# A change to a kernel

A Trainium2 kernel in Tile. Each change is traced through the code before it is run; then its result is given, and at the end why.

## The inputs

The reference program's inputs, by name, type and shape:

~~~text
x: float32 [8, 100, 1024]
ctx_2048: float32 [8, 722, 1024]
L0_attn_Wq: float32 [1024, 1024]
L0_attn_Wk: float32 [1024, 1024]
L0_attn_Wv: float32 [1024, 2048]
L0_attn_Wg: float32 [1024, 2048]
L0_attn_Wo: float32 [2048, 1024]
L0_attn_g_norm_weight: float32 [256]
L0_xattn_wq: float32 [1024, 2048]
L0_xattn_wk: float32 [1024, 512]
L0_xattn_wv: float32 [1024, 512]
L0_xattn_wo: float32 [2048, 1024]
L0_xattn_wk_ctx: float32 [1024, 512]
L0_xattn_wv_ctx: float32 [1024, 512]
L0_xattn_q_norm_w: float32 [128]
L0_xattn_k_norm_w: float32 [128]
L0_ffn_w_gate: float32 [4096, 1024]
L0_ffn_w_up: float32 [4096, 1024]
L0_ffn_w_down: float32 [1024, 4096]
~~~

## The kernel

This version passes the check below.

~~~python
import math
import concourse.bass as bass
import concourse.tile as tile
from concourse import bass_isa, mybir
from concourse.masks import make_identity
from concourse._compat import with_exitstack
F32 = mybir.dt.float32
FR = mybir.dt.float32r
AF = mybir.ActivationFunctionType
ALU = mybir.AluOpType
PSUM = bass.MemoryType.PSUM
DRAM = bass.MemoryType.DRAM
RED = bass_isa.ReduceOp
P = 128
B, T, D = 8, 100, 1024
NB = 4
N = NB * T
KT = D // P
QT = KT // 2
SC, SH = 722, 362
SN = [SH, SC - SH]
NC = 7
ORDER = (6, 5, 0, 1, 2, 3, 4)
C5 = SC - 5 * P
R6 = SC + T - 6 * P
T6 = T - R6
N6 = 4 * R6
NH1 = 8
NKV = 4
NHID = 32
GRP = 4
UNITS = NHID // 2
NE = 6
LAST = 3
CUT = 4 * T
NEG = -1.0e30
LN_EXP = "natural_log_exp_and_others"
@with_exitstack
def decoder_layer(ctx, tc, xT, cT, w1, wo1, w2, wo2, wc, w3, wd, gw, qw, kw, trig, dec, mask, out):
    nc = tc.nc
    def sbuf(name, bufs, side=None):
        return tc.tile_pool(name=name, bufs=bufs, side=side, reuse_waits="tile")
    cp = ctx.enter_context(sbuf("const", 1))
    wp = ctx.enter_context(sbuf("wp", 1))
    dr = ctx.enter_context(tc.tile_pool(name="dr", bufs=1, space=DRAM))
    ps = ctx.enter_context(tc.tile_pool(name="ps", bufs=1, space=PSUM))
    banks = {"a": 3, "s": 4, "v": 1}
    def bank(tag):
        return ps.tile([P, 512], F32, tag=tag, name=tag, bufs=banks[tag])
    def f32(ap):
        return ap.bitcast(F32)
    def bt(ap):
        return ap.rearrange("p (b t) -> p b t", b=NB)
    def split(dst, src):
        split2(dst[:, 0], dst[:, 1], src)
    def split2(hi, lo, src):
        nc.scalar.copy(hi, src)
        nc.vector.tensor_tensor(lo, src, f32(hi), ALU.subtract)
    def load_w(src):
        st = wp.tile([P, KT * P], F32, tag="wst", name="wst", bufs=3)
        nc.sync.dma_start(out=st, in_=src)
        w = wp.tile([P, 2, KT * P], FR, tag="w", name="w", bufs=4)
        split(w, st)
        return w
    def load_ws(i):
        w = wp.tile([P, 2, KT * P], FR, tag="w", name="w", bufs=4)
        nc.sync.dma_start(out=f32(w), in_=f32(wcd[i]))
        return w
    def mm3(acc, lh, ll, rh, rl, start, stop):
        nc.tensor.matmul(acc, lh, rh, start=start, stop=False)
        nc.tensor.matmul(acc, lh, rl, start=False, stop=False)
        nc.tensor.matmul(acc, ll, rh, start=False, stop=stop)
    def mmw(acc, w, k, rh, rl, start, stop):
        c = slice(k * P, (k + 1) * P)
        mm3(acc, w[:, 0, c], w[:, 1, c], rh, rl, start, stop)
    turn = [0]
    def acc_tag():
        turn[0] += 1
        return "aaasss"[turn[0] % 6]
    def proj(w, z, n=N, tag="a"):
        acc = bank(tag)[:, :n]
        for k in range(KT):
            t = z[k // QT]
            mmw(acc, w, k, t[:, 0, k % QT, :n], t[:, 1, k % QT, :n], k == 0, k == KT - 1)
        return acc
    def ln_exp():
        tc.keep_in_program_order(nc.scalar.preload_act_table_set(LN_EXP))
    def inv_root(pool, ss, eps, n=N):
        r = pool.tile([P, n], F32, tag="r0", name="r0")
        nc.scalar.activation(r, ss, AF.Ln, bias=eps)
        nc.scalar.activation(r, r, AF.Exp, scale=-0.5)
        q = pool.tile([P, n], F32, tag="r1", name="r1")
        nc.scalar.activation(q, r, AF.Square)
        nc.vector.scalar_tensor_tensor(q, ss, eps, q, ALU.add, ALU.mult)
        nc.vector.scalar_tensor_tensor(q, q, 3.0, r, ALU.subtract, ALU.mult)
        return q
    def all_red(pool, x, tag, op=RED.add):
        y = pool.tile([P, N], F32, tag=tag, name=tag)
        nc.gpsimd.partition_all_reduce(y, x, P, op)
        return y
    def rope(pool, acc, cosw, sinw, tag="t1"):
        t1 = pool.tile([P, N], F32, tag=tag, name=tag)
        t2 = pool.tile([P, N], F32, tag="t2", name="t2")
        a = bt(acc)
        h = P // 2
        nc.vector.tensor_tensor(bt(t1), a, cosw[:, None, :].to_broadcast([P, NB, T]), ALU.mult)
        nc.vector.tensor_tensor(bt(t2[0:h]), a[h:P], sinw[h:P, None, :].to_broadcast([h, NB, T]), ALU.mult)
        nc.vector.tensor_tensor(bt(t2[h:P]), a[0:h], sinw[0:h, None, :].to_broadcast([h, NB, T]), ALU.mult)
        nc.vector.tensor_tensor(t1, t1, t2, ALU.add)
        return t1
    def tokens_first(pool, acc):
        vt = pool.tile([P, N], F32, tag="vt", name="vt", bufs=1)
        nc.scalar.copy(vt, acc)
        tr = bank("s")
        for b in range(NB):
            nc.tensor.transpose(tr[0:T, b * P:(b + 1) * P], vt[:, b * T:(b + 1) * T], ident)
        return tr[0:T]
    o1d = dr.tile([NH1, P, 2, 2, 2, N], FR, name="o1d")
    qd = dr.tile([NKV, 4, P, B, 2, T], FR, name="qd")
    kd = dr.tile([NKV, P, B, 2, T], FR, name="kd")
    vd = dr.tile([NKV, T, B, 2, P], FR, name="vd")
    o2d = dr.tile([B, P, NKV, 4, 2, T], FR, name="o2d")
    zd = dr.tile([2, P, KT, N], F32, name="zd")
    zd2 = dr.tile([2, P, KT, N], F32, name="zd2")
    wcd = dr.tile([2 * NKV, P, 2, KT * P], FR, name="wcd")
    bigpool = sbuf("big", 2 * KT // QT)
    bp = bigpool.__enter__()
    def big(shape):
        return bp.tile(shape, FR, tag="big", name="big")
    ident = cp.tile([P, P], F32, name="ident")
    make_identity(nc, ident)
    onem = cp.tile([P, P], F32, name="onem")
    nc.vector.memset(onem, 1.0 / D)
    onem7 = cp.tile([P, P], F32, name="onem7")
    nc.vector.memset(onem7, 1.0 / (D - P))
    def const(v, name):
        t = cp.tile([P, 1], F32, name=name)
        nc.vector.memset(t, v)
        return t
    eps_ln = const(1e-5, "eps_ln")
    eps_o = const(256e-5, "eps_o")
    eps_k = const(128e-6, "eps_k")
    rks = []
    for i in range(2):
        rk = cp.tile([P, 6], F32, name=f"rk{i}")
        nc.vector.memset(rk, 1.0)
        rks.append(rk)
    msk = cp.tile([P, 2, T], F32, name="msk")
    wts = cp.tile([P, 4], F32, name="wts")
    gws = cp.tile([P, 2], F32, name="gws")
    kws = cp.tile([P, 1], F32, name="kws")
    tq = cp.tile([P, 2, T], F32, name="tq")
    tk = cp.tile([P, 2, T], F32, name="tk")
    def load_constants(p):
        trg = p.tile([P, 4, T], F32, name="trg", bufs=1)
        dcy = p.tile([T, NH1, T], F32, name="dcy", bufs=1)
        nc.sync.dma_start(out=trg, in_=trig)
        nc.sync.dma_start(out=dcy, in_=dec)
        nc.sync.dma_start(out=msk, in_=mask)
        nc.sync.dma_start(out=wts[:, 0:2], in_=gw)
        nc.sync.dma_start(out=wts[:, 2:3], in_=qw)
        nc.sync.dma_start(out=wts[:, 3:4], in_=kw)
        nc.vector.tensor_scalar(gws, wts[:, 0:2], -8.0, None, ALU.mult)
        nc.vector.tensor_scalar(kws, wts[:, 3:4], -0.5 * math.sqrt(P), None, ALU.mult)
        nc.vector.tensor_scalar(tq, trg[:, 2:4], wts[:, 2:3], None, ALU.mult)
        nc.vector.tensor_scalar(tk, trg[:, 2:4], wts[:, 3:4], None, ALU.mult)
        return trg, dcy
    def out_proj(half, w, load_o, res, yp, ybufs, p, make_z, dst, after=None):
        og = load_o(half)
        y = yp.tile([P, KT, N], F32, tag="y", name="y", bufs=ybufs)
        s1 = p.tile([P, N], F32, tag="s1", name="s1", bufs=2)
        first = 4 if half == 0 else 1
        for ms in [range(first)] + [[m] for m in range(first, KT)]:
            accs = [bank(("aaasaaaa", "sssaaass")[half][m])[:, :N] for m in ms]
            for c in range(2):
                for m, acc in zip(ms, accs):
                    wt = load_w(w[m, c])
                    for k in range(KT):
                        kt = c * KT + k
                        rh, rl = og(kt)
                        a = acc if len(rh.shape) == 2 else bt(acc)
                        mmw(a, wt, k, rh, rl, kt == 0, kt == 2 * KT - 1)
            for m, acc in zip(ms, accs):
                rs = yp.tile([P, N], F32, tag="rs", name="rs", bufs=2)
                nc.sync.dma_start(out=rs, in_=res[half, :, m])
                if half == 1 and m == KT - 1:
                    early = norm_early(y, s1, onem7, p, KT - 1)
                    nc.vector.tensor_tensor(rs, rs, early[0], ALU.subtract)
                nc.vector.tensor_tensor(y[:, m], acc, rs, ALU.add)
                if half == 0 or m < KT - 1:
                    add_up(s1, y, m)
        z = make_z(half)
        if half == 0:
            norm(y, s1, p, lambda m: dst[half, :, m], z)
        else:
            norm_late(y, early, p, KT - 1, lambda m: dst[half, :, m], z)
        if after is not None:
            after(half, y)
        return z
    def add_up(s1, y, m):
        if m > 0:
            nc.vector.tensor_tensor(s1, y[:, 0] if m == 1 else s1, y[:, m], ALU.add)
    def squares(y, p, ms):
        s2 = None
        for m in ms:
            sq = p.tile([P, y.shape[2]], F32, tag="sq", name="sq", bufs=2)
            nc.scalar.activation(sq, y[:, m], AF.Square)
            if s2 is None:
                s2 = sq
            else:
                s3 = p.tile([P, y.shape[2]], F32, tag="s2", name="s2", bufs=2)
                nc.vector.tensor_tensor(s3, s2, sq, ALU.add)
                s2 = s3
        return s2
    def scaled(y, r, dst, z=None):
        for m in range(KT):
            nc.vector.scalar_tensor_tensor(y[:, m], y[:, m], -0.5, r, ALU.mult, ALU.mult)
            if z is not None:
                split(z[m // QT][:, :, m % QT], y[:, m])
            nc.sync.dma_start(out=dst(m), in_=y[:, m])
    def norm(y, s1, p, dst, z=None):
        n = y.shape[2]
        mean = bank("s")[:, :n]
        nc.tensor.matmul(mean, onem, s1, start=True, stop=True)
        for m in range(KT):
            nc.vector.tensor_tensor(y[:, m], y[:, m], mean, ALU.subtract)
        var = bank("v")[:, :n]
        nc.tensor.matmul(var, onem, squares(y, p, range(KT)), start=True, stop=True)
        vs = p.tile([P, n], F32, tag="vs", name="vs")
        nc.scalar.copy(vs, var)
        r = inv_root(p, vs, eps_ln, n)
        scaled(y, r, dst, z)
    def norm_early(y, s1, ones, p, ne):
        n = y.shape[2]
        mean = bank("s")[:, :n]
        nc.tensor.matmul(mean, ones, s1, start=True, stop=True)
        for m in range(ne):
            nc.vector.tensor_tensor(y[:, m], y[:, m], mean, ALU.subtract)
        var = bank("v")[:, :n]
        nc.tensor.matmul(var, onem, squares(y, p, range(ne)), start=True, stop=False)
        return mean, var
    def norm_late(y, early, p, ne, dst, z=None):
        n = y.shape[2]
        late = range(ne, KT)
        delta = bank("s")[:, :n]
        for m in late:
            nc.tensor.matmul(delta, onem, y[:, m], start=m == ne, stop=m == KT - 1)
        for m in late:
            nc.tensor.matmul(early[1], onem, squares(y, p, [m]), start=False, stop=m == KT - 1)
        vs = p.tile([P, n], F32, tag="vs", name="vs")
        nc.scalar.activation(vs, delta, AF.Square)
        nc.vector.tensor_tensor(vs, early[1], vs, ALU.subtract)
        r = inv_root(p, vs, eps_ln, n)
        for m in range(KT):
            nc.vector.tensor_tensor(y[:, m], y[:, m], delta, ALU.subtract)
        scaled(y, r, dst, z)
    with sbuf("l1", 2) as p:
        x = []
        for half in range(2):
            z = [big([P, 2, QT, N]) for _ in range(2)]
            if half == 0:
                w0 = load_w(w1[0, 0])
            for k in range(0, KT, 2):
                xs = p.tile([P, 2, N], F32, tag="xs", name="xs", bufs=4)
                nc.sync.dma_start(out=xs, in_=xT[half, :, k:k + 2])
                for i in range(2):
                    split(z[k // QT][:, :, k % QT + i], xs[:, i])
            if half == 0:
                trg, dcy = load_constants(p)
            x.append(z)
        for h in range(NH1):
            qk = [[None, None], [None, None]]
            for i in range(2):
                w = w0 if h == 0 and i == 0 else load_w(w1[h, i])
                for half in range(2):
                    t = rope(p, proj(w, x[half]), trg[:, 2 * i], trg[:, 2 * i + 1], f"qk{i}")
                    qk[i][half] = t
            v = [[None, None], [None, None]]
            for blk in range(2):
                w = load_w(w1[h, 2 + blk])
                for half in range(2):
                    tr = tokens_first(p, proj(w, x[half]))
                    vv = p.tile([T, NB * P], F32, tag=f"v{blk}", name="vv")
                    nc.scalar.copy(vv, tr)
                    v[half][blk] = vv
            oo, sq = [[None, None], [None, None]], [[None, None], [None, None]]
            for half in range(2):
                q, k = qk[0][half], qk[1][half]
                pf = p.tile([T, NB, T], F32, tag="pf", name="pf")
                s = bt(bank("v")[0:T, :N])
                for b in range(NB):
                    e = slice(b * T, (b + 1) * T)
                    nc.tensor.matmul(s[:, b], k[:, e], q[:, e], start=True, stop=True)
                nc.vector.tensor_tensor(pf, s, dcy[:, h, None, :].to_broadcast([T, NB, T]), ALU.mult)
                for blk in range(2):
                    vv = v[half][blk]
                    ot = p.tile([P, N], F32, tag=f"ot{blk}", name="ot")
                    o = bank("s")[:, :N]
                    for b in range(NB):
                        nc.tensor.matmul(bt(o)[:, b], vv[:, b * P:(b + 1) * P], pf[:, b], start=True, stop=True)
                    nc.scalar.copy(ot, o)
                    s_ = p.tile([P, N], F32, tag=f"sq{blk}", name="sq")
                    nc.scalar.activation(s_, ot, AF.Square)
                    oo[half][blk] = ot
                    sq[half][blk] = s_
                nc.vector.tensor_tensor(sq[half][0], sq[half][0], sq[half][1], ALU.add)
            w = load_w(wc[h])
            nc.sync.dma_start(out=f32(wcd[h]), in_=f32(w))
            wg = [load_w(w1[h, 4 + blk]) for blk in range(2)]
            g = [[None, None], [None, None]]
            for half in range(2):
                for blk in range(2):
                    gs = p.tile([P, N], F32, tag=f"g{blk}", name="gs")
                    nc.scalar.activation(gs, proj(wg[blk], x[half]), AF.Silu)
                    g[half][blk] = gs
            ln_exp()
            for half in range(2):
                r = inv_root(p, all_red(p, sq[half][0], "ss"), eps_o)
                for blk in range(2):
                    t = oo[half][blk]
                    nc.vector.scalar_tensor_tensor(t, t, gws[:, blk:blk + 1], r, ALU.mult, ALU.mult)
                    nc.vector.tensor_tensor(t, t, g[half][blk], ALU.mult)
                    of = p.tile([P, 2, N], FR, tag="of", name="of")
                    split(of, t)
                    nc.sync.dma_start(out=f32(o1d[h, :, half, blk]), in_=f32(of))
    def load_o1(half):
        t = [big([P, 2, 2, 2, N]) for _ in range(4)]
        for h in range(NH1):
            nc.sync.dma_start(out=f32(t[h // 2][:, h % 2]), in_=f32(o1d[h, :, half]))
        return lambda k: (t[k // 4][:, k // 2 % 2, k % 2, 0], t[k // 4][:, k // 2 % 2, k % 2, 1])
    z1pool = sbuf("z1", 4)
    z1p = z1pool.__enter__()
    with sbuf("ln1", 1) as p:
        z1 = [out_proj(half, wo1, load_o1, xT, p, 2, p, lambda _: [z1p.tile([P, 2, QT, N], FR, tag="z", name="z")
                                                                 for _ in range(2)], zd) for half in range(2)]
    kapool = sbuf("ka", 2, "right")
    ka = kapool.__enter__()
    with sbuf("l2", 2) as p:
        for kv in range(NKV):
            for i0, i1 in ((0, 4), (4, 6)) if kv == 0 else ((0, 2), (2, 4), (4, 6)):
                ws = [load_w(w2[kv, i]) for i in range(i0, i1)]
                for half in range(2):
                    bs = slice(half * NB, (half + 1) * NB)
                    for i in range(i0, i1):
                        acc = proj(ws[i - i0], z1[half], tag=acc_tag())
                        if i == 5:
                            tr = tokens_first(p, acc).rearrange("p (b d) -> p b d", b=NB)
                            vs = p.tile([T, NB, 2, P], FR, tag="vs", name="vs", bufs=1)
                            split2(vs[:, :, 0], vs[:, :, 1], tr)
                            nc.sync.dma_start(out=f32(vd[kv, :, bs]), in_=f32(vs))
                            continue
                        sq = p.tile([P, N], F32, tag="sq", name="sq")
                        nc.scalar.activation(sq, acc, AF.Square)
                        ss = all_red(p, sq, "ss")
                        tb = tq if i < 4 else tk
                        t = rope(p, acc, tb[:, 0], tb[:, 1])
                        r = inv_root(p, ss, eps_k)
                        nc.vector.scalar_tensor_tensor(
                            t, t, -0.5 if i < 4 else -0.5 * math.sqrt(P), r, ALU.mult, ALU.mult)
                        d = p.tile([P, NB, 2, T], FR, tag="d", name="d", bufs=3)
                        split2(d[:, :, 0], d[:, :, 1], bt(t))
                        nc.sync.dma_start(out=f32(qd[kv, i, :, bs] if i < 4 else kd[kv, :, bs]), in_=f32(d))
    z1pool.__exit__(None, None, None)
    y2pool = sbuf("y2", 1)
    y2p = y2pool.__enter__()
    with sbuf("cx", 2) as p, sbuf("c1", 1) as p1:
        for b in range(B):
            cz = []
            for hf in range(2):
                n = SN[hf]
                z = [big([P, 2, QT, SH]) for _ in range(2)]
                for k in range(0, KT, 2):
                    cs = wp.tile([P, KT * P], F32, tag="wst", name="cs", bufs=3)
                    cs = cs[:, :2 * n].rearrange("p (k n) -> p k n", k=2)
                    nc.sync.dma_start(out=cs, in_=cT[b, :, k:k + 2, hf * SH:hf * SH + n])
                    split(z[k // QT][:, :, k % QT:k % QT + 2, :n], cs)
                cz.append(z)
            for kv in range(NKV):
                kall = ka.tile([P, 2, SC + T], FR, tag="kall", name="kall")
                nc.sync.dma_start(out=f32(kall[:, :, SC:]), in_=f32(kd[kv, :, b]))
                vall = p.tile([P, NC, 2, P], FR, tag="vall", name="vall")
                nc.sync.dma_start(out=f32(vall[C5:P, 5]), in_=f32(vd[kv, 0:P - C5, b]))
                nc.sync.dma_start(out=f32(vall[0:R6, 6]), in_=f32(vd[kv, P - C5:T, b]))
                q = p.tile([P, 4, 2, T], FR, tag="q", name="q")
                nc.sync.dma_start(out=f32(q).rearrange("p h l t -> p h (l t)"),
                                  in_=f32(qd[kv, :, :, b]).rearrange("h p l t -> p h (l t)"))
                wk, wv = load_ws(2 * kv), load_ws(2 * kv + 1)
                sq = ka.tile([P, SC], F32, tag="ksq", name="ksq", bufs=1)
                ss = ka.tile([P, 6 * P], F32, tag="kss", name="kss", bufs=1)
                nc.gpsimd.memset(ss[:, SC:], 1.0)
                for hf in range(2):
                    n, at = SN[hf], slice(hf * SH, hf * SH + SN[hf])
                    acc = proj(wk, cz[hf], n)
                    nc.scalar.activation(sq[:, at], acc, AF.Square)
                    nc.gpsimd.partition_all_reduce(ss[:, at], sq[:, at], P, RED.add)
                    nc.scalar.activation(kall[:, 0, at], acc, AF.Copy, scale=kws)
                    nc.vector.scalar_tensor_tensor(kall[:, 1, at], acc, kws, f32(kall[:, 0, at]), ALU.mult, ALU.subtract)
                vt = p.tile([P, SC], F32, bufs=1, tag="cvt", name="cvt")
                for hf in range(2):
                    nc.scalar.copy(vt[:, hf * SH:hf * SH + SN[hf]], proj(wv, cz[hf], SN[hf]))
                for c0, c1, rows in ((0, 3, P), (3, 5, P), (5, 6, C5)):
                    tr = bank("s")
                    for c in range(c0, c1):
                        nc.tensor.transpose(tr[0:rows, (c - c0) * P:(c - c0 + 1) * P], vt[:, c * P:c * P + rows], ident)
                    src = tr[0:rows, 0:(c1 - c0) * P].rearrange("p (c d) -> p c d", d=P)
                    split2(vall[0:rows, c0:c1, 0], vall[0:rows, c0:c1, 1], src)
                row = dr.tile([6, P], F32, tag="row", name="row", bufs=2)
                nc.sync.dma_start(out=row.rearrange("c p -> (c p)")[None, :], in_=ss[0:1])
                rr = p.tile([P, 6], F32, tag="rr", name="rr")
                with nc.allow_non_contiguous_dma("a row turned into a column"):
                    nc.sync.dma_start(out=rr, in_=row.rearrange("c p -> p c"))
                r0 = p.tile([P, 6], F32, tag="rr0", name="rr0")
                nc.scalar.activation(r0, rr, AF.Ln, bias=eps_k)
                nc.scalar.activation(r0, r0, AF.Exp, scale=-0.5)
                r1 = p.tile([P, 6], F32, tag="rr1", name="rr1")
                nc.vector.tensor_tensor(r1, r0, r0, ALU.mult)
                nc.vector.scalar_tensor_tensor(r1, rr, eps_k, r1, ALU.add, ALU.mult)
                rk = rks[kv % 2]
                nc.vector.scalar_tensor_tensor(rk[:, 0:5], r1[:, 0:5], 3.0, r0[:, 0:5], ALU.subtract, ALU.mult)
                nc.vector.scalar_tensor_tensor(rk[0:C5, 5:6], r1[0:C5, 5:6], 3.0, r0[0:C5, 5:6], ALU.subtract, ALU.mult)
                s = p1.tile([P, NC, N], F32, tag="s", name="s")
                mx = p.tile([P, N], F32, tag="mx", name="mx")
                def part(ap, c):
                    ap = bt(ap)
                    return ap[0:R6, :, T6:] if c == 6 else ap
                for j, c in enumerate(ORDER):
                    rows, n, t0 = (R6, N6, T6) if c == 6 else (P, N, 0)
                    sp = bank("s")[0:rows, :n]
                    kh, kl = (kall[:, i, c * P:c * P + rows] for i in range(2))
                    mm3(bt(sp), kh, kl, q[:, :, 0, t0:], q[:, :, 1, t0:], True, True)
                    sc = s[0:rows, j, :n]
                    if c >= 5:
                        nc.vector.scalar_tensor_tensor(
                            bt(sc), bt(sp), rk[:, 5:6] if c == 5 else 1.0,
                            msk[0:rows, c - 5, None, t0:].to_broadcast([rows, 4, T - t0]), ALU.mult, ALU.add)
                    else:
                        nc.scalar.activation(sc, sp, AF.Copy, scale=rk[:, c:c + 1])
                        nc.vector.tensor_tensor(mx, s[:, 1] if j == 2 else mx, sc, ALU.max)
                    if j == 2:
                        m6 = part(mx, 6)
                        nc.vector.tensor_tensor(m6, m6, bt(s[0:R6, 0, :N6]), ALU.max)
                mb = all_red(p, mx, "mb", RED.max)
                ph = p1.tile([P, NC, N], FR, tag="ph", name="ph")
                pl = p1.tile([P, NC, N], FR, tag="pl", name="pl")
                sm = p.tile([P, N], F32, tag="mx", name="sm")
                for j0, j1 in ((0, 1), (1, 3), (3, 5), (5, 7)):
                    if j0 == 0:
                        e = s[0:R6, 0, :N6]
                        nc.vector.tensor_tensor(bt(e), bt(e), part(mb, 6), ALU.subtract)
                        hl = ph[0:R6, 0, :N6], pl[0:R6, 0, :N6]
                    else:
                        e = s[:, j0:j1]
                        nc.vector.tensor_tensor(e, e, mb[:, None, :].to_broadcast([P, j1 - j0, N]), ALU.subtract)
                        hl = ph[:, j0:j1], pl[:, j0:j1]
                    nc.scalar.activation(e, e, AF.Exp)
                    split2(*hl, e)
                    for j in range(max(j0, 2), j1):
                        nc.vector.tensor_tensor(sm, s[:, 1] if j == 2 else sm, s[:, j], ALU.add)
                    if j0 == 1:
                        s6 = part(sm, 6)
                        nc.vector.tensor_tensor(s6, s6, bt(s[0:R6, 0, :N6]), ALU.add)
                sb = all_red(p, sm, "mb")
                ov = bank("v")[:, :N]
                for j in (1, 0, 2, 3, 4, 5, 6):
                    c = ORDER[j]
                    rows, n = (R6, N6) if c == 6 else (P, N)
                    o = bt(ov)[:, :, T6:] if c == 6 else bt(ov)
                    mm3(o, vall[0:rows, c, 0], vall[0:rows, c, 1], bt(ph[0:rows, j, :n]), bt(pl[0:rows, j, :n]),
                        j == 1, j == NC - 1)
                r = p.tile([P, N], F32, bufs=1, tag="r0", name="r0")
                nc.scalar.activation(r, sb, AF.Ln)
                nc.scalar.activation(r, r, AF.Exp, scale=-1.0)
                nc.vector.tensor_tensor(sb, sb, r, ALU.mult)
                nc.vector.scalar_tensor_tensor(r, sb, 2.0, r, ALU.subtract, ALU.mult)
                of = p.tile([P, N], F32, bufs=1, tag="ofs", name="ofs")
                nc.vector.scalar_tensor_tensor(of, ov, -1.0, r, ALU.mult, ALU.mult)
                oh = p.tile([P, 4, 2, T], FR, bufs=1, tag="oh", name="oh")
                split2(oh[:, :, 0], oh[:, :, 1], bt(of))
                nc.sync.dma_start(out=f32(o2d[b, :, kv]), in_=f32(oh))
    def load_o2(half):
        t = [big([P, NB, 4, 2, T]) for _ in range(NKV)]
        for g in range(NKV):
            nc.sync.dma_start(
                out=f32(t[g]).rearrange("p b h l t -> p b (h l t)"),
                in_=f32(o2d[half * NB:(half + 1) * NB, :, g]).rearrange("b p h l t -> p b (h l t)"))
        return lambda k: (t[k // 4][:, :, k % 4, 0], t[k // 4][:, :, k % 4, 1])
    kapool.__exit__(None, None, None)
    fp = ctx.enter_context(sbuf("fp", 1, "right"))
    z2pool = sbuf("z2", 1, "right")
    z2p = z2pool.__enter__()
    zb, ys = {}, []
    def z_tile(name):
        return z2p.tile([P, 2, QT, N], FR, tag=name, name=name)
    def temp(bufs=8):
        return fp.tile([P, N], F32, tag="s", name="s", bufs=bufs)
    zz = fp.tile([P, 2, 2, QT, N], FR, tag="y2", name="zz")
    def make_z2(half):
        if half == 0:
            return [z_tile("b11"), zz[:, 0]]
        return [zz[:, 1], z_tile("b22")]
    def mix(dst, pairs):
        for j, (a, b, op) in enumerate(pairs):
            if not isinstance(a, bass.AP):
                rs = y2p.tile([P, N], F32, tag="rs", name="rs", bufs=2)
                nc.sync.dma_start(out=rs, in_=zd2[0, :, a])
                a = rs
            t = y2p.tile([P, N], F32, tag="mix", name="mix")
            nc.vector.tensor_tensor(t, a, b, op)
            split(dst[:, :, j], t)
    def after2(half, y):
        ys.append(y)
        if half == 0:
            zb["b21-b11"] = z_tile("b21-b11")
            mix(zb["b21-b11"], [(y[:, QT + j], y[:, j], ALU.subtract) for j in range(QT)])
    def mix_all(y):
        js = range(QT)
        for name, pairs in (("b11+b22", [(j, y[:, QT + j], ALU.add) for j in js]),
                            ("b12-b22", [(y[:, j], y[:, QT + j], ALU.subtract) for j in js]),
                            ("b21+b22", [(QT + j, y[:, QT + j], ALU.add) for j in js]),
                            ("b11+b12", [(j, y[:, j], ALU.add) for j in js])):
            zb[name] = big([P, 2, QT, N])
            mix(zb[name], pairs)
    with sbuf("lnp2", 1) as p:
        z2 = [out_proj(half, wo2, load_o2, zd, y2p, 1, p, make_z2, zd2, after2) for half in range(2)]
    zb["b11"], zb["b22"] = z2[0][0], z2[1][1]
    ring = [0]
    def next_bank():
        ring[0] += 1
        return bank("aaassssv"[ring[0] % 8])[:, :N]
    H = QT * P
    def load_raw(src):
        st = wp.tile([P, KT * P], F32, tag="wst", name="wst", bufs=3)
        nc.sync.dma_start(out=st, in_=src)
        return st
    def w_pair(*ops):
        w = wp.tile([P, 2, KT * P], FR, tag="w", name="w", bufs=4)
        for c, (x, y, op, keep) in enumerate(ops):
            t = x
            if y is not None:
                t = fp.tile([P, H], F32, tag="as", name="as") if keep else x
                nc.vector.tensor_tensor(t, x, y, op)
            e = slice(c * H, (c + 1) * H)
            split2(w[:, 0, e], w[:, 1, e], t)
        return w
    def first_pair(i, part, r1=None):
        r1 = load_raw(w3[i + 1, part]) if r1 is None else r1
        a21, a22 = r1[:, :H], r1[:, H:]
        return w_pair((a21, a22, ALU.add, True), (a22, None, None, True))
    def seven(i, part, t0=None):
        r0, r1 = load_raw(w3[i, part]), load_raw(w3[i + 1, part])
        a11, a12, a21, a22 = r0[:, :H], r0[:, H:], r1[:, :H], r1[:, H:]
        t0 = first_pair(i, part, r1) if t0 is None else t0
        t1 = w_pair((a11, a22, ALU.add, True), (a11, None, None, True))
        t2 = w_pair((a12, a22, ALU.subtract, True), (a21, a11, ALU.subtract, False))
        t3 = w_pair((a11, a12, ALU.add, False))
        def prod(w, c, z):
            acc = next_bank()
            for k in range(QT):
                e = slice(c * H + k * P, c * H + (k + 1) * P)
                mm3(acc, w[:, 0, e], w[:, 1, e], zb[z][:, 0, k], zb[z][:, 1, k], k == 0, k == QT - 1)
            return acc
        def copied(acc):
            t = temp()
            nc.scalar.copy(t, acc)
            return t
        def add(t, x, y, op=ALU.add):
            nc.vector.tensor_tensor(t, x, y, op)
        s2 = copied(prod(t0, 0, "b11"))
        s4 = copied(prod(t0, 1, "b21-b11"))
        add(s2, s2, s4)
        s1 = copied(prod(t1, 0, "b11+b22"))
        add(s1, s1, s4)
        add(s4, s1, s2, ALU.subtract)
        s3 = copied(prod(t1, 1, "b12-b22"))
        add(s4, s4, s3)
        add(s1, s1, prod(t2, 0, "b21+b22"))
        add(s4, s4, prod(t2, 1, "b11+b12"))
        m5 = prod(t3, 0, "b22")
        add(s1, s1, m5, ALU.subtract)
        add(s3, s3, m5)
        return s1, s3, s2, s4
    ws = [[load_w(w3[i, part]) for part in range(2)] for i in range(2)]
    gs = []
    for half in range(2):
        for i in range(2):
            ag, au = (proj(w, z2[half], tag=acc_tag()) for w in ws[i])
            t = temp()
            nc.scalar.activation(t, ag, AF.Silu)
            nc.vector.tensor_tensor(t, t, au, ALU.mult)
            gs.append(t)
    t0s = [first_pair(2, part) for part in range(2)]
    mix_all(ys[1])
    y2pool.__exit__(None, None, None)
    with sbuf("ff", 1) as p:
        def new_hid():
            return [p.tile([P, 2, 2 * N], FR, tag="hd", name="hd", bufs=4) for _ in range(2)]
        def gate(i, t0=None):
            g = seven(i, 0, t0)
            for t in g:
                nc.scalar.activation(t, t, AF.Silu)
            return g
        def hidden(i, g, t0=None, make=new_hid):
            u = seven(i, 1, t0)
            hid = make()
            for n, (a, b) in enumerate(zip(g, u)):
                nc.vector.tensor_tensor(a, a, b, ALU.mult)
                split(hid[n // 2][:, :, n % 2 * N:(n % 2 + 1) * N], a)
            return hid
        def load_wd(u, mq):
            return load_w(wd[u, mq])
        def into_y2(ws, hid, m, a, e):
            acc = bank(acc_tag())[:, :e - a]
            for k, h in enumerate(hid):
                mmw(acc, ws[k // 2], m % QT * 2 + k % 2, h[:, 0, a:e], h[:, 1, a:e], k == 0, k == len(hid) - 1)
            nc.vector.tensor_tensor(y2[:, m, a:e], y2[:, m, a:e], acc, ALU.add)
        def down(units, hid):
            for mq in range(2):
                ws = [load_wd(u, mq) for u in units]
                for m in range(mq * QT, (mq + 1) * QT):
                    for half in range(2):
                        into_y2(ws, hid, m, half * N, (half + 1) * N)
        hid = new_hid()
        for n, t in enumerate(gs):
            split(hid[n % 2][:, :, n // 2 * N:(n // 2 + 1) * N], t)
        y2 = fp.tile([P, KT, 2 * N], F32, tag="y2", name="y2")
        for half in range(2):
            nc.sync.dma_start(out=y2[:, :, half * N:(half + 1) * N], in_=zd2[half])
        g = gate(2, t0s[0])
        hid += hidden(2, g, t0s[1])
        units = [0, 1]
        for u in range(2, UNITS - 1):
            g = gate(2 * u)
            if len(units) == 2 or u == UNITS - LAST + 1:
                down(units, hid)
                units, hid = [], []
            hid += hidden(2 * u, g)
            units.append(u)
        def last_hid():
            z2pool.__exit__(None, None, None)
            lp = ctx.enter_context(sbuf("last", 1, "right"))
            return [lp.tile([P, 2, 2 * N], FR, tag=f"hd{i}", name="hd") for i in range(2)]
        g = gate(2 * UNITS - 2)
        hid += hidden(2 * UNITS - 2, g, make=last_hid)
        units.append(UNITS - 1)
        ln_exp()
        ws = [[load_wd(u, mq) for u in units] for mq in range(2)]
        with sbuf("ln3", 2, "right") as lnp:
            ones6 = lnp.tile([P, P], F32, tag="ones6", name="ones6", bufs=1)
            nc.vector.memset(ones6, 1.0 / (NE * P))
            for a, e in ((0, CUT), (CUT, 2 * N)):
                s1 = lnp.tile([P, e - a], F32, tag="s1", name="s1", bufs=2)
                y = y2[:, :, a:e]
                for m in range(KT):
                    if a > 0 and m >= NE:
                        if m == NE:
                            early = norm_early(y, s1, ones6, lnp, NE)
                        nc.vector.tensor_tensor(y[:, m], y[:, m], early[0], ALU.subtract)
                    into_y2(ws[m // QT], hid, m, a, e)
                    if a == 0 or m < NE:
                        add_up(s1, y, m)
                if a == 0:
                    norm(y, s1, lnp, lambda m: out[:, m, a:e])
                else:
                    norm_late(y, early, lnp, NE, lambda m: out[:, m, a:e])
    bigpool.__exit__(None, None, None)
def _chunks(w, n):
    import numpy as np
    K, M = w.shape
    a = w.reshape(K // (n * P), n, P, M // P, P)
    return np.ascontiguousarray(a.transpose(3, 0, 2, 1, 4)).reshape(M // P, K // (n * P), P, n * P)
def _constants():
    import numpy as np
    inv = 1.0 / 10000.0 ** (np.arange(0, P, 2, dtype=np.float32) / np.float32(P))
    fr = np.arange(T, dtype=np.float32)[:, None] * inv.astype(np.float32)[None, :]
    cos, sin = np.cos(fr).T, np.sin(fr).T
    c = np.concatenate([cos, cos], 0)
    s = np.concatenate([sin, -sin], 0)
    sc = np.float32(P ** -0.5)
    trig = np.stack([c * sc, s * sc, c, s], 1).astype(np.float32)
    gamma = 1.0 - np.exp2(-5.0 - np.arange(NH1, dtype=np.float64))
    i = np.arange(T)
    diff = i[None, :] - i[:, None]
    d = np.where(diff[None] >= 0, np.exp2(np.log2(gamma)[:, None, None] * np.maximum(diff, 0)[None]), 0.0)
    dec = np.ascontiguousarray(d.transpose(1, 0, 2)).astype(np.float32)
    own = np.where(diff < 0, np.float32(NEG), np.float32(0.0)).astype(np.float32)
    mask = np.zeros((P, 2, T), np.float32)
    mask[C5:, 0] = own[:P - C5]
    mask[:R6, 1] = own[P - C5:]
    return trig, dec, mask
def kernel(**inputs):
    import numpy as np
    import concourse.bacc as bacc
    from concourse.bass_utils import run_bass_kernel_spmd as run
    a = {k: np.asarray(v) for k, v in inputs.items()}
    xT = a["x"].reshape(2, N, KT, P).transpose(0, 3, 2, 1)
    cT = a["ctx_2048"].reshape(B, SC, KT, P).transpose(0, 3, 2, 1)
    q, k, v, g = (_chunks(a["L0_attn_W" + c], KT)[:, 0] for c in "qkvg")
    w1 = np.concatenate([q[:, None], k[:, None], v.reshape(NH1, 2, P, -1), g.reshape(NH1, 2, P, -1)], 1)
    wo1 = _chunks(a["L0_attn_Wo"], KT)
    q, k, v = (_chunks(a["L0_xattn_w" + c], KT)[:, 0] for c in "qkv")
    w2 = np.concatenate([q.reshape(NKV, 4, P, -1), k[:, None], v[:, None]], 1)
    wo2 = _chunks(a["L0_xattn_wo"], KT)
    k, v = (_chunks(a["L0_xattn_w%s_ctx" % c], KT)[:, 0] for c in "kv")
    wc = np.stack([k, v], 1).reshape(2 * NKV, P, -1)
    g, u = (_chunks(a["L0_ffn_w_" + c].T, KT)[:, 0] for c in ("gate", "up"))
    w3 = np.stack([g, u], 1)
    wd = _chunks(a["L0_ffn_w_down"].T, 2).reshape(2, QT, UNITS, P, 2 * P).transpose(2, 0, 3, 1, 4)
    wd = wd.reshape(UNITS, 2, P, KT * P)
    gw = a["L0_attn_g_norm_weight"].reshape(2, P).T
    qw = a["L0_xattn_q_norm_w"].reshape(P, 1)
    kw = a["L0_xattn_k_norm_w"].reshape(P, 1)
    trig, dec, mask = _constants()
    ins = dict(xT=xT, cT=cT, w1=w1, wo1=wo1, w2=w2, wo2=wo2, wc=wc, w3=w3, wd=wd, gw=gw, qw=qw, kw=kw,
               trig=trig, dec=dec, mask=mask)
    nc = bacc.Bacc("TRN2", target_bir_lowering=False, num_devices=1)
    arrays, args = {}, []
    for name, arr in ins.items():
        arr = np.ascontiguousarray(arr)
        arrays["in_" + name] = arr
        args.append(nc.dram_tensor("in_" + name, arr.shape, mybir.dt.from_np(arr.dtype), kind="ExternalInput").ap())
    args.append(nc.dram_tensor("out_y", (P, KT, 2 * N), F32, kind="ExternalOutput").ap())
    with tile.TileContext(nc, schedule_with_timeline_sim=True) as tc:
        decoder_layer(tc, *args)
    r = run(nc, [arrays], core_ids=[0])
    y = np.asarray(r.results[0]["out_y"])
    return np.ascontiguousarray(y.reshape(P, KT, B, T).transpose(2, 3, 1, 0)).reshape(B, T, D)
~~~

## The check

Each version is built for the chip and then run in the instruction-level simulator with its race detector on. The run must end, and the outputs must be finite and agree with the reference within bounds. A version can fail by a data race, a semaphore race, a deadlock, NaN or inf, wrong values, a read of memory that it has not written, or a refusal by the build. The simulator fills memory that was never written with NaN and refuses most reads of bytes that still belong to an earlier tile. Tile gives a tile its slot at its first write; tiles of one tag take their slots in the order in which the code first writes them, while other ready work may be reordered; a deadlock over slots is found when the kernel is built.

## Change 1, to the kernel above

~~~diff
--- before.py
+++ after.py
@@ -630,7 +630,7 @@
         units = [0, 1]
         for u in range(2, UNITS - 1):
             g = gate(2 * u)
-            if len(units) == 2 or u == UNITS - LAST + 1:
+            if len(units) == 2 or u == UNITS - LAST:
                 down(units, hid)
                 units, hid = [], []
             hid += hidden(2 * u, g)
~~~

### Trace

1. The diff has one hunk. In the unit loop the flush test changes from `u == UNITS - LAST + 1` to `u == UNITS - LAST`. With UNITS = 16 and LAST = 3 the literal moves from 14 to 13. It touches the grouping in `units` and `hid`, and so the "hd" tiles (4 slots), the weight tiles of tag "w" (4 slots), the staging tag "wst" (3 slots) and the tail's `ws`.

2. The loop `for u in range(2, UNITS - 1)` runs u = 2..14, run here by hand. At u = 2 `units` is [0, 1], so `down` runs and `units` becomes [2]. At u = 3 the length is 1 and 3 is not 13, so `units` becomes [2, 3]. Even u flushes and odd u fills in the same way. At u = 12 units [10, 11] are flushed and `units` becomes [12]. Old code: u = 13 gives [12, 13], u = 14 flushes by length, leaving [14], and the tail holds [14, 15]. The old literal 14 coincided with a flush that the length already caused.

3. New code: at u = 13 the length is 1 but the second test holds, so `down([12], hid)` runs with two hidden tiles. `units` becomes [13]. At u = 14 the length is 1 and 14 is not 13, so there is no flush and `units` becomes [13, 14]. After the loop `units.append(UNITS - 1)` gives [13, 14, 15].

4. Does every unit still reach y2 once? Unit 12 goes through `down`, and 13, 14 and 15 through the tail. In `into_y2`, `ws[k // 2]` with six hidden tiles gives k // 2 = 0, 1, 2, matching three weights. The sum is complete, so the arithmetic holds.

5. Do the "hd" slots suffice? Unit 12's two tiles have their last reads in `down` at u = 13. Units 13 and 14 take two each, four in all, matching `bufs=4`. Unit 15 uses `last_hid`, which takes two tiles from the pool "last" under tags hd0 and hd1. That closes.

6. Do the "w" slots suffice in the tail? `ws = [[load_wd(u, mq) for u in units] for mq in range(2)]` now makes 2 x 3 = 6 tiles of tag "w"; it used to make 4. `load_w` says `wp.tile([P, 2, KT * P], FR, tag="w", name="w", bufs=4)`. In order they are W0 = (mq 0, 13), W1 = (0, 14), W2 = (0, 15), W3 = (1, 13), W4 = (1, 14), W5 = (1, 15). W0..W3 fill the slots once the earlier weights are released. W4 needs W0's slot and W5 needs W1's.

7. When is W0 released? The tail loops over `((0, CUT), (CUT, 2 * N))`, that is columns 0..400 and then 400..800, and in each `into_y2(ws[m // QT], hid, m, a, e)` uses `ws[0]` for m = 0..3 and `ws[1]` for m = 4..7. W0's last reader is therefore the second block at m = 3. W4's first reader is the first block at m = 4, with k = 2.

8. Could the scheduler pull the second block's m = 0..3 ahead of the first block's m = 4..7 and so free W0? The y2 columns are disjoint, so data alone does not forbid it. PSUM banks need a look. `acc_tag` walks "aaasss", so any four consecutive calls include at least one "s". The first block's accumulators for m = 4..7 may be first written with W3, which is resident, but none can finish without W4 and W5.

9. Between the blocks stands `norm(y, s1, lnp, ...)`, whose `mean = bank("s")` is first written by `nc.tensor.matmul(mean, onem, s1, ...)`. `s1` takes in y[:, 4] to y[:, 7] through `add_up`, which need W4 and W5. Tiles of one tag are first written in code order, so an "s" accumulator of the second block's m = 0..3 cannot be written before `mean`. At least one of those four is an "s" bank, and it reads W0, W1 and W2.

10. The cycle is closed: W4's load waits for W0's release, W0's release waits for the second block's "s" accumulator, that accumulator waits for `mean`, `mean` waits for s1, and s1 waits for W4. No reordering breaks it. In the old tail four tiles occupied four slots and nothing had to be released.

11. Remaining place: `down([12], hid)` loads one weight per mq, used and freed within its own mq pass, so it adds no pressure. No tile grows in size, so space is unaffected.

12. Weighing: values, hidden slots and space are sound, while six weights held across two column blocks in four slots form a certain wait cycle on every schedule. The forecast is a deadlock over the "w" slots, found at build time.

Verdict before the run: it deadlocks (chance of passing: 3 in 100).

### Result

The version deadlocked.

~~~text
DeadlockException: Deadlock detected!
Tile w_23787 (needed by I-23788, InstTensorCopy from kernel.py::57) is waiting for a slot of tag 'w' (without tag= or offset=, a tile's tag is its name) of pool 'wp' (bufs=4); all of that tag's slots are held by w_23767, w_23772, w_23777, w_23782.
Tile a_24098 (needed by I-24099, InstMatmult from kernel.py::70) is waiting for a slot of tag 'a' (without tag= or offset=, a tile's tag is its name) of pool 'ps' (bufs=3); all of that tag's slots are held by a_23905, a_23926, a_23947.
If the tiles on a line above must be live at the same time, raise bufs= for their tag or give some of them another tag.
  line 722, in kernel: with tile.TileContext(nc, schedule_with_timeline_sim=True) as tc:
~~~

## Trying a fix

Steps 6 to 10 found this: w_23787 is W4, and w_23767, w_23772, w_23777 and w_23782 are W0 to W3. The a_24098 line likely follows from it. A repair must limit tail weights to one mq pass of one block; raising bufs=4 would cost space.

~~~diff
--- before.py
+++ after.py
@@ -644,5 +644,4 @@
         units.append(UNITS - 1)
         ln_exp()
-        ws = [[load_wd(u, mq) for u in units] for mq in range(2)]
         with sbuf("ln3", 2, "right") as lnp:
             ones6 = lnp.tile([P, P], F32, tag="ones6", name="ones6", bufs=1)
@@ -652,9 +651,11 @@
                 y = y2[:, :, a:e]
                 for m in range(KT):
+                    if m % QT == 0:
+                        ws = [load_wd(u, m // QT) for u in units]
                     if a > 0 and m >= NE:
                         if m == NE:
                             early = norm_early(y, s1, ones6, lnp, NE)
                         nc.vector.tensor_tensor(y[:, m], y[:, m], early[0], ALU.subtract)
-                    into_y2(ws[m // QT], hid, m, a, e)
+                    into_y2(ws, hid, m, a, e)
                     if a == 0 or m < NE:
                         add_up(s1, y, m)
~~~

Each group of four m values now loads three weights and finishes with them before the next group needs its slots, so four slots suffice and no release waits across norm. The three-unit tail stays. There are twelve loads instead of six, but staging tiles are freed by each split and no tile grows. The remaining risk is a space or order fault that the deadlock hid; the hidden tiles and PSUM tags count out, so it weighs little. Chance of passing: 93 in 100.

The patched version passed the check.

The run confirms that four "w" slots carry the three-unit tail; the patched version was not run on a chip. The patch cures the fault and keeps the change, but the weights no longer stay resident over both column blocks: twelve loads, not six. The try's "A repair must limit tail weights to one mq pass of one block" is too strong: enough slots for all six weights, under tag "w" or split over tags, would also break the wait if they fit.

## Why change 1 failed

The rule, from the message and the check's slot rule: a tile waits until a slot of its tag is released, and no schedule helps when that release lies behind work that needs the waiting tile. Before the change the tail held two units, so its four weights filled the four slots and none had to be released between the column blocks.

On a chip. The build stops while the instructions are being ordered, so no program exists and nothing reaches a chip.

The trace in hindsight. Steps 6 to 10 decided it. Recounted: old tail 2 x 2 = 4 weights, new 2 x 3 = 6; W4 is first read at m = 4 with k = 2; four consecutive `acc_tag` calls always include an "s". The "a" tiles that the message also lists fit the remark of step 8 that first-block accumulators may start but not finish. No second fault showed: the patched version passed with the flush at 13 in place.

To carry over. When a change alters how many units a flush leaves for the tail, multiply the tail's list by the loads per unit and compare with the tag's `bufs`. If it is larger, check whether the first tiles' last readers stand behind work that needs the later tiles.
